# A change to a kernel

A Trainium2 kernel in raw Bass. Each change is traced through the code before it is run; then its result is given, and at the end why.

## The inputs

From the reference program:

~~~python
kernel_name = 'mk_seq_postln_d1_jaxref_r4_702da6'
_drawn_inputs = setup_inputs
def setup_inputs(seed: int=0):
    np.random.seed(seed)
    _w = jnp.asarray
    def _L0_attn_setup():
        import jax, jax.numpy as jnp
        import numpy as np
        B, T, D = (4, 512, 256)
        def ste_sign(x):
            return jax.lax.stop_gradient(jnp.sign(x) - x) + x
        key = jax.random.key(seed)
        kx, kq, kk, kv = jax.random.split(key, 4)
        return {'x': jax.random.normal(kx, (B, T, D), dtype=jnp.float32), 'bv_q': jax.random.normal(kq, (D,), dtype=jnp.float32) * 0.02, 'bv_k': jax.random.normal(kk, (D,), dtype=jnp.float32) * 0.02, 'bv_v': jax.random.normal(kv, (D,), dtype=jnp.float32) * 0.02}
    _L0_attn_in = _L0_attn_setup()
    def _L0_ffn_setup():
        import math
        import jax, jax.numpy as jnp
        import numpy as np
        CAPACITY_FACTOR = 1.25
        key = jax.random.key(seed)
        ks = jax.random.split(key, 5)
        B, S, H, F, E = (4, 1024, 256, 256, 32)
        scale_in = 1.0 / math.sqrt(H)
        scale_mid = 1.0 / math.sqrt(F)
        return {'x': jax.random.normal(ks[0], (B, S, H), dtype=jnp.float32), 'w_router': jax.random.normal(ks[1], (H, E), dtype=jnp.float32) * scale_in, 'w_gate': jax.random.normal(ks[2], (E, H, F), dtype=jnp.float32) * scale_in, 'w_up': jax.random.normal(ks[3], (E, H, F), dtype=jnp.float32) * scale_in, 'w_down': jax.random.normal(ks[4], (E, F, H), dtype=jnp.float32) * scale_mid}
    _L0_ffn_in = _L0_ffn_setup()
    _d = {'L0_attn_x': _L0_attn_in['x'], 'L0_attn_bv_q': _L0_attn_in['bv_q'], 'L0_attn_bv_k': _L0_attn_in['bv_k'], 'L0_attn_bv_v': _L0_attn_in['bv_v'], 'L0_ffn_w_router': _L0_ffn_in['w_router'], 'L0_ffn_w_gate': _L0_ffn_in['w_gate'], 'L0_ffn_w_up': _L0_ffn_in['w_up'], 'L0_ffn_w_down': _L0_ffn_in['w_down']}
    _x0 = _d['L0_attn_x']
    _d['L0_attn_x'] = jax.random.normal(jax.random.fold_in(jax.random.key(seed), 1), (4, 2048, 256), dtype=_x0.dtype)
    del _x0
    return _d
def setup_inputs(seed=0):
    import zlib
    import numpy as np
    out = dict(_drawn_inputs(seed))
    spreads = {}
    factors = {}
    for name, (base, spread) in spreads.items():
        noise = np.random.default_rng([zlib.crc32(name.encode()), seed]).standard_normal(out[name].shape)
        drawn = base * np.exp(spread * noise) if base else spread * noise
        out[name] = jnp.asarray(drawn.astype(out[name].dtype))
    for name, factor in factors.items():
        out[name] = (out[name] * factor).astype(out[name].dtype)
    return out
~~~

## The kernel

This version passes the check below. Parts that the changes do not touch are left out, as marked.

~~~python
from contextlib import ExitStack
import numpy as np
import concourse.bass as bass
from concourse import mybir
ALU = mybir.AluOpType
ACT = mybir.ActivationFunctionType
AX_X = mybir.AxisListType.X
F32 = mybir.dt.float32
F32R = mybir.dt.float32r
BF16 = mybir.dt.bfloat16
U32 = mybir.dt.uint32
P = 128
EPS = 1e-5
MASKED = -30000.0
SKIP = 65536.0
NOBODY = 1 << 20
GT = 4
GQ = GT * P
WRING = 5
SB = 4
PV = SB
SUM = {0: (4, 4), 1: (13, 13), 2: (23, 24), 3: (40, 40)}
STATS = {3: 1, 0: 6, 1: 17, 2: 25}
NORM = {3: (6, 6, 7, 7), 0: (10, 11, 11, 11), 1: (21, 22, 23, 23), 2: (30, 31, 31, 32)}
TURN = {3: 5, 0: 11, 1: 20, 2: 29}
COPY = {3: 9, 0: 14, 1: 23, 2: 33}
ROUTE = {3: 6, 0: 12, 1: 24, 2: 30}
LCOPY = {3: 9, 0: 16, 1: 28, 2: 34}
LTURN = {3: 6, 0: 13, 1: 26, 2: 31}
PICK = {3: 9, 0: 16, 1: 29, 2: 33}
COUNT = {3: 8, 0: 17, 1: 28, 2: 34}
EXPS = {3: 14, 0: 18, 1: 31, 2: 35}
PLACE = {3: 11, 0: 20, 1: 30, 2: 38}
GATE = {3: (14, 15), 0: (18, 19), 1: (30, 30), 2: (37, 39)}
AHEAD = (0, 1)
SIGN = {2: 0, 3: 17, 0: 25, 1: 37}
PREP = {2: 6, 3: 17, 0: 35, 1: 36}
QUERY = {2: 7, 3: 20, 0: 26, 1: 39}
KEY = {1: (1, 3), 2: (8, 10), 3: (24, 24), 0: (31, 33)}
VHIGH = {2: 13, 3: 26, 0: 34, 1: 39}
def kernel_body(nc, x, bv_q, bv_k, bv_v, w_router, w_gate, w_up, w_down, out):
    B, T, D = x.shape
    E, _, F = w_gate.shape
    NT = B * T // P
    NG = T // GQ
    DC, FC = D // P, F // P
    N_TOK = B * T
    CAP = -(-5 * N_TOK // (4 * E))
    ROW = D + 2
    CT = -(-CAP // P)
    CFULL = CAP // P
    CREST = CAP - CFULL * P
    SLOTS = E * CAP
    ZR = 2
    assert NG == 4 and DC == 2 and FC == 2 and NT == 64 and CREST > 0 and E == 32
    STEPS = [(g, j) for g in range(NG) for j in range(GT * g + GT)]
    OFF = [0, 4, 12, 24]
    NS = len(STEPS)
    END = [OFF[g] + GT * g + GT for g in range(NG)]
    U = 4
    assert (E - 4) % U == 0
    out_rows = out.rearrange("b t d -> (b t) d")
    buf = nc.dram_tensor("expert_rows", [SLOTS, ROW], F32)
    buf_rows = buf.ap()
    with ExitStack() as ctx:
        def sb(name, shape, dt):
            return ctx.enter_context(nc.sbuf_tensor(name, shape, dt))
        def sem(name):
            return ctx.enter_context(nc.semaphore(name))
        ps = ctx.enter_context(nc.psum_tensor("ps", [P, 8, 512], F32))
# ... lines 71 to 81 left out
        bv_row = sb("bv_row", [P, D], F32)
        qk_sgn = sb("qk_sgn", [P, DC], F32)
        w_r = sb("w_r", [P, DC, E], F32)
        spare = sb("spare", [P, 1], F32)
        xall = sb("xall", [P, NT, D], F32)
        v_hl = sb("v_hl", [P, 2, T // P, D], F32R)
        sgn = sb("sgn", [P, DC, GT, P], BF16)
        q_t = sb("q_t", [P, NG, DC, GQ], BF16)
        k_t = sb("k_t", [P, DC, T], BF16)
        a_buf = sb("a_buf", [P, 2 * FC * CAP], F32)
        hl_ring = sb("hl_ring", [P, 2, WRING, GQ], F32R)
        res_even = sb("res", [P, GT, D], F32)
        stats = sb("stats", [P, 2, GT, 6], F32)
# ... lines 95 to 97 left out
        alone = sb("alone", [P, 2, GT, D], F32)
        x1_t = sb("x1_t", [P, DC, GQ], F32)
        lg_t = sb("lg_t", [P, P], F32)
        top = sb("top", [P, GT], F32)
        topd = sb("topd", [P, GT], F32)
        hot = sb("hot", [P, 2, GT + 1, E], BF16)
        below = sb("below", [P, GT, E], F32)
        sg = sb("sg", [P, 2, GT, E], F32)
        quot = sb("quot", [P, GT, E], F32)
        pm = sb("pm", [P, GT, E], F32)
        rt = sb("rt", [P, 2, GT], F32)
        slot = sb("slot", [P, 2, GT], U32)
        raw = xall[:, 0:6 * U, :].rearrange("p (s k) f -> p s k f", k=6)
        WK = 5
        w_h, w_l = (v_hl[:, n, 0:WK * 3, :].rearrange("p (s k) f -> p s k f", s=3) for n in range(2))
        r_flat = hl_ring[:, :, :, :].rearrange("p a r t -> p (a r t)")
        XN = DC * 2 * CAP
        x_h, x_l = (r_flat[:, n * 2 * XN:(n + 1) * 2 * XN].rearrange("p (s k t) -> p s k t", s=2, t=2 * CAP)
                    for n in range(2))
        HN = FC * CAP
        act_s = a_buf[:, 0:HN].rearrange("p (k t) -> p k t", k=FC)
        act_h = a_buf[:, HN:2 * HN].rearrange("p (s t) -> p s t", s=2)
        act_r = sb("act_r", [P, 2, 2, CAP + CREST], F32R)
        xs = sb("xs", [P, U, CT, ROW], F32)
        zero = xs[:, 0, :, :].rearrange("p a w -> p (a w)")[:, 0:ZR * ROW]
        RO = CT * ROW
        res_odd = xs[:, :, :, :].rearrange("p s t w -> p (s t w)")[:, RO:RO + GT * D]\
            .rearrange("p (i d) -> p i d", d=D)
        res = (res_even, res_odd)
        z = sb("z", [P, 2, CT, D], F32)
        v_f32 = z[:, :, :, :].rearrange("p a t d -> p (a t) d")[:, 0:GT, :]
        zst = sb("zst", [P, CT, 6], F32)
        zmv = sb("zmv", [P, 2, CT, 2], F32)
        zrs = sb("zrs", [P, 2, 4, CT], F32)
        zq = sb("zq", [P, 5, CT], F32)
        ids = sb("ids", [P, U, CT], U32)
        o_s = alone[:, :, 0:CT, :]
        x_in = [sem(f"x_in{q}") for q in range(NG)]
        bvec_in = sem("bvec_in")
        bv_row_in = sem("bv_row_in")
        w_r_in = sem("w_r_in")
        zero_step = sem("zero_step")
        zero_out = sem("zero_out")
        consts = sem("consts")
        consts_step = sem("consts_step")
        table_ready = sem("table_ready")
        bsgn_ready = sem("bsgn_ready")
        bv_row_ready = sem("bv_row_ready")
        qksgn_ready = sem("qksgn_ready")
        sgn_ready = sem("sgn_ready")
        vs_ready = sem("vs_ready")
        vs_first = sem("vs_first")
        vh_first = sem("vh_first")
        v_first = sem("v_first")
        vh_ready = sem("vh_ready")
        v_ready = sem("v_ready")
        sgn_turned = sem("sgn_turned")
        qt_ready = sem("qt_ready")
        qt_in = sem("qt_in")
        kt_ready = sem("kt_ready")
        scores_ready = sem("scores_ready")
        a_ready = sem("a_ready")
        ah_ready = sem("ah_ready")
        al_ready = sem("al_ready")
        pv_done = sem("pv_done")
        res_ready = sem("res_ready")
        stats_step = sem("stats_step")
        mv_ready = sem("mv_ready")
        rstd_step = sem("rstd_step")
        x1_ready = sem("x1_ready")
        x1_late = sem("x1_late")
        x1_turned = sem("x1_turned")
        x1t_ready = sem("x1t_ready")
        x1t_late = sem("x1t_late")
        lgt_done = sem("lgt_done")
        lgt_ready = sem("lgt_ready")
        logits_done = sem("logits_done")
        route_step = sem("route_step")
        hot_ready = sem("hot_ready")
        below_ready = sem("below_ready")
        sg_ready = sem("sg_ready")
        counts_done = sem("counts_done")
        pos_read = sem("pos_read")
        seen_ready = sem("seen_ready")
        gate_step = sem("gate_step")
        gate_ready = sem("gate_ready")
        slot_ready = sem("slot_ready")
        tok_step = sem("tok_step")
        alone_ready = sem("alone_ready")
        alone_out = [sem(f"alone_out{i}") for i in range(2)]
        scattered = [sem(f"scattered{i}") for i in range(2)]
        raw_in = [sem(f"raw_in{i}") for i in range(U)]
        xs_in = [sem(f"xs_in{i}") for i in range(U)]
        rest_in = [sem(f"rest_in{i}") for i in range(U)]
        xs_turned = sem("xs_turned")
        xh_ready = sem("xh_ready")
        xl_ready = sem("xl_ready")
        wh_ready = sem("wh_ready")
        wl_ready = sem("wl_ready")
        silu_ready = sem("silu_ready")
        pad_ready = sem("pad_ready")
        hp_ready = sem("hp_ready")
        hh_ready = sem("hh_ready")
        hl_ready = sem("hl_ready")
        h_ready = sem("h_ready")
        gu_done = sem("gu_done")
        y_done = sem("y_done")
        z_step = sem("z_step")
        zst_step = sem("zst_step")
        zmv_clear = sem("zmv_clear")
        zmv_ready = sem("zmv_ready")
        zr_step = sem("zr_step")
        zrs_ready = sem("zrs_ready")
        zq_step = sem("zq_step")
        root_ready = sem("root_ready")
        ids_half = sem("ids_half")
        ids_ready = sem("ids_ready")
        os_ready = sem("os_ready")
        os_out = [sem(f"os_out{i}") for i in range(2)]
        def atleast(eng, s, value, settle=False):
            if isinstance(value, int) and value <= 0:
                return
            if settle and not isinstance(value, int):
                value = eng.to_reg(value)
                eng.wait_ge(consts, 10)
            eng.wait_ge(s, value)
        block = ctx.enter_context(nc.Block())
        M0, M1 = 6, 7
        RN = 8
        logits = ps[:, M0, 0:GT * E].rearrange("p (i e) -> p i e", e=E)
        own_pos, over = (ps[:, M0, (GT + n) * E:(GT + n) * E + GT] for n in range(2))
        def x1_by_act(G, tiles):
            return G * GT + (min(tiles, GT // 2) if isinstance(G, int) and G == B * NG - 1 else tiles)
        def tiles_of(e):
            return range(CFULL + e % 2)
        def tiles_to(e):
            return (2 * CFULL + 1) * (e // 2) + CFULL * (e % 2)
        def turned_cols(e):
            return (e % 2) * CAP, (e % 2) * CAP + CAP
        def tile_cols(e, t):
            if t == CFULL:
                return (0, CREST) if e % 2 else (CFULL * P, CAP)
            lo = t * P + (e % 2) * CREST
            return lo, lo + P
        def pair_tile_cols(e, t):
            if t == CFULL:
                return (0, P) if e % 2 else (CFULL * P, CFULL * P + P)
            lo = t * P + (e % 2) * P
            return lo, lo + P
        def own_cols(e):
            return (e % 2) * CREST, (e % 2) * CREST + CAP
        def cols(k):
            g, j = STEPS[k]
            return g, j, max(0, j - GT * g) * P
        @block.sync
        def _(sp):
            def load_x(b, q):
                src = x[b, q * GQ:(q + 1) * GQ, :].rearrange("(i p) d -> p i d", p=P)
                sp.dma_start(xall[:, bass.ds(b * (T // P) + GT * q, GT), :], src).then_inc(x_in[q], 16)
            load_x(0, 0)
# ... lines 258 to 269 left out
            def store_alone(G, par):
                atleast(sp, alone_ready, G + 1)
                dst = out_rows[bass.ds(G * GQ, GQ), :].rearrange("(i p) d -> p i d", p=P)
                sp.dma_start(dst, alone[:, par, :, :]).then_inc(alone_out[par], 16)
            def turn_signs(b, q):
                sp.wait_ge(sgn_ready, b * NG + q + 1)
                sp.wait_ge(scores_ready, (b - 1) * NS + min(NS, OFF[3] + GT * q + GT))
                sp.dma_start(q_t[:, q, :, :].rearrange("p c (i t) -> p (c i) t", t=P),
                             sgn[:, :, :, :].rearrange("p c i d -> p (c i d)"), transpose=True).then_inc(qt_in, 16)
            def next_x(b, q):
                sp.wait_ge(v_ready, (b - 1) * NG + q + 1)
                sp.wait_ge(sgn_ready, (b - 1) * NG + q + 1)
                load_x(b, q)
            for b in range(1, B):
                G = (b - 1) * NG
# ... lines 285 to 301 left out
            def load_raw(e, s):
                for n, w in enumerate((w_gate, w_up, w_down)):
                    sp.dma_start(raw[:, s, 2 * n:2 * n + 2, :],
                                 w[e].rearrange("(c p) f -> p c f", p=P)).then_inc(raw_in[s], 16)
            def load_xs(e):
                rows = buf_rows[e * CAP:e * CAP + CFULL * P, :]
                sp.dma_start(xs[:, e % U, 0:CFULL, :], rows.rearrange("(i p) w -> p i w", p=P))\
                    .then_inc(xs_in[e % U], 16)
            def load_rest(m):
                for h in range(2):
                    e = 2 * m + h
                    sp.dma_start(xs[h * CREST:(h + 1) * CREST, m % U, CFULL, :],
                                 buf_rows[e * CAP + CFULL * P:(e + 1) * CAP, :]).then_inc(rest_in[m % U], 16)
# ... lines 315 to 343 left out
        def _(pool):
# ... lines 345 to 369 left out
            def values_signed(b, q):
                atleast(pool, x_in[q], (b + 1) * 16, settle=True)
                atleast(pool, v_ready, b * NG + q, settle=True)
                g_.tensor_tensor(v_f32, xall[:, bass.ds(b * (T // P) + GT * q, GT), :],
                                 bv_row[:, :].unsqueeze(1).broadcast_to([P, GT, D]), ALU.mult).then_inc(vs_ready, 1)
            def values_low(b, q):
                sl = slice(GT * q, GT * q + GT)
                atleast(pool, vh_ready, b * NG + q + 1, settle=True)
                g_.tensor_tensor(v_hl[:, 1, sl, :], v_f32, v_hl[:, 0, sl, :].bitcast(F32), ALU.subtract)\
                    .then_inc(v_ready, 1)
            def rstd(G, par):
# ... lines 381 to 384 left out
                var = mv[:, :, 1]
                g_.tensor_scalar(small[:, 0, :], var, EPS, None, ALU.add).then_inc(rstd_step, 1)
                g_.tensor_tensor(small[:, 6, :], mv[:, :, 0], mone[:, :], ALU.mult).then_inc(rstd_step, 1)
                atleast(pool, rstd_step, base + 2, settle=True)
                g_.tensor_tensor(small[:, 1, :], small[:, 0, :], mhalf[:, :], ALU.pow).then_inc(rstd_step, 1)
                atleast(pool, rstd_step, base + 3, settle=True)
                g_.tensor_tensor(small[:, 7, :], small[:, 6, :], small[:, 1, :], ALU.mult).then_inc(rstd_step, 1)
                g_.tensor_tensor(small[:, 2, :], var, small[:, 1, :], ALU.mult).then_inc(rstd_step, 1)
                atleast(pool, rstd_step, base + 5, settle=True)
                g_.tensor_tensor(small[:, 3, :], small[:, 2, :], small[:, 1, :], ALU.mult).then_inc(rstd_step, 1)
                atleast(pool, rstd_step, base + 6, settle=True)
                g_.tensor_scalar(small[:, 4, :], small[:, 3, :], EPS / 4, None, ALU.add).then_inc(rstd_step, 1)
                atleast(pool, rstd_step, base + 7, settle=True)
                g_.tensor_tensor(small[:, 5, :], small[:, 4, :], mhalf[:, :], ALU.pow).then_inc(rstd_step, 1)
            def rows_alone(G, half, par):
                atleast(pool, rstd_step, G * RN + RN, settle=True)
                atleast(pool, x1_ready, x1_by_act(G, GT), settle=True)
                atleast(pool, alone_out[par], half * 16, settle=True)
                g_.tensor_tensor(alone[:, par, :, :], xrow[:, par, :, 0:D],
                                 small[:, 5, :].unsqueeze(2).broadcast_to([P, GT, D]), ALU.mult)\
                    .then_inc(alone_ready, 1)
            def token_numbers(G, par):
                g_.tensor_copy(xrow[:, par, :, D + 1].bitcast(U32), tok[:, :]).then_inc(tok_step, 1)
                atleast(pool, tok_step, G * 2 + 1, settle=True)
                g_.tensor_scalar(tok[:, :], tok[:, :], float(GQ), None, ALU.add).then_inc(tok_step, 1)
                atleast(pool, tok_step, G * 2 + 2, settle=True)
            def scatter(G, par):
                atleast(pool, gate_ready, G + 1, settle=True)
                atleast(pool, slot_ready, G + 1, settle=True)
                for i in range(GT):
                    g_.indirect_dma_start(
                        out=buf_rows, out_offset=bass.IndirectOffsetOnAxis(ap=slot[:, par, i:i + 1], axis=0),
                        in_=xrow[:, par, i, :], in_offset=None, bounds_check=SLOTS - 1,
                        oob_is_err=False).then_inc(scattered[par], 16)
            def batch(b, first, last):
                n = b * NG
                if not first:
                    rstd(n - 1, 1)
                    rows_alone(n - 1, 2 * b - 1, 1)
                    token_numbers(n - 1, 1)
                rstd(n, 0)
                values_signed(b, 2)
                values_low(b, 2)
                rows_alone(n, 2 * b, 0)
                token_numbers(n, 0)
                if not first:
                    scatter(n - 1, 1)
                rstd(n + 1, 1)
                values_signed(b, 3)
                if first:
                    pool.wait_ge(zero_out, 16 * (SLOTS // (P * ZR)))
                rows_alone(n + 1, 2 * b, 1)
                token_numbers(n + 1, 1)
                scatter(n, 0)
                rstd(n + 2, 0)
                values_low(b, 3)
                if not last:
                    values_signed(b + 1, 0)
                rows_alone(n + 2, 2 * b + 1, 0)
                token_numbers(n + 2, 0)
                scatter(n + 1, 1)
                if not last:
                    values_low(b + 1, 0)
                    values_signed(b + 1, 1)
                if not last:
                    scatter(n + 2, 0)
                    values_low(b + 1, 1)
            pool.wait_ge(consts, 10)
            pool.wait_ge(bv_row_ready, 1)
            pool.wait_ge(x_in[0], 16)
            g_.tensor_tensor(v_f32[:, 0:1, :], xall[:, 0:1, :], bv_row[:, :].unsqueeze(1), ALU.mult)\
                .then_inc(vs_first, 1)
            g_.tensor_tensor(v_f32[:, 1:GT, :], xall[:, 1:GT, :],
                             bv_row[:, :].unsqueeze(1).broadcast_to([P, GT - 1, D]), ALU.mult).then_inc(vs_ready, 1)
            pool.wait_ge(v_first, 1)
            pool.wait_ge(v_ready, 1)
            values_signed(0, 1)
            values_low(0, 1)
            batch(0, True, False)
            for b in range(1, B - 1):
                batch(b, False, False)
            batch(B - 1, False, True)
            last = (B - 1) * NG
            def numbers(R, n):
                e, p = R * U + n, n % 2
                pool.wait_ge(xs_in[e % U], 16 * (e // U + 1))
                atleast(pool, os_out[p], 16 * (CFULL + p) * (e // 2 - 1))
                g_.tensor_copy(ids[:, e % U, 0:CFULL], xs[:, e % U, 0:CFULL, D + 1].bitcast(U32)).then_inc(ids_half, 1)
                if p == 1:
                    m = e // 2
                    pool.wait_ge(rest_in[m % U], 32 * (m // U + 1))
                    g_.tensor_copy(ids[:, e % U, CFULL:CT], xs[:, m % U, CFULL:CT, D + 1].bitcast(U32))\
                        .then_inc(ids_half, 1)
                pool.wait_ge(ids_half, 3 * (e // 2) + 1 + 2 * p)
                pool.sem_inc(ids_ready, 1)
            def second_rstd(R, n):
                e, p = R * U + n, n % 2
                ct = CFULL + p
                pool.wait_ge(zmv_ready, tiles_to(e + 1))
                g_.tensor_scalar(zrs[:, p, 0, 0:ct], zmv[:, p, 0:ct, 1], EPS / 4, None, ALU.add).then_inc(zr_step, 1)
                g_.tensor_tensor(zrs[:, p, 3, 0:ct], zmv[:, p, 0:ct, 0], mone[:, 0:ct], ALU.mult).then_inc(zr_step, 1)
                pool.wait_ge(zr_step, 3 * e + 2)
                g_.tensor_tensor(zrs[:, p, 1, 0:ct], zrs[:, p, 0, 0:ct], mhalf[:, 0:ct], ALU.pow)\
                    .then_inc(zr_step, 1)
                pool.wait_ge(zr_step, 3 * e + 3)
                g_.tensor_tensor(zrs[:, p, 2, 0:ct], zrs[:, p, 3, 0:ct], zrs[:, p, 1, 0:ct], ALU.mult)\
                    .then_inc(zrs_ready, 1)
            def store(R, n, tiles):
                e, p = R * U + n, n % 2
                pool.wait_ge(ids_ready, e + 1)
                for t in tiles:
                    pool.wait_ge(os_ready, tiles_to(e) + t + 1)
                    g_.indirect_dma_start(
                        out=out_rows, out_offset=bass.IndirectOffsetOnAxis(ap=ids[:, e % U, t:t + 1], axis=0),
                        in_=o_s[:, p, t, :], in_offset=None, bounds_check=N_TOK - 1,
                        oob_is_err=False).then_inc(os_out[p], 16)
            rstd(last + 3, 1)
            scatter(last + 2, 0)
            pool.wait_ge(x1_ready, x1_by_act(last + 3, GT))
            pool.wait_ge(x1_late, GT // 2)
            token_numbers(last + 3, 1)
            scatter(last + 3, 1)
            rows_alone(last + 3, 2 * B - 1, 1)
            def turn(R, n):
                if n >= 3:
                    store(R, n - 3, range(1))
                if n >= 2:
                    second_rstd(R, n - 2)
                numbers(R, n)
                if n >= 3:
                    store(R, n - 3, tiles_of(n - 3)[1:])
# ... lines 516 to 523 left out
            RL = (E - 4) // U
# ... lines 525 to 533 left out
        def _(act):
# ... lines 535 to 537 left out
            def signs(b, q):
                act.wait_ge(x_in[q], (b + 1) * 16)
                if b > 0:
                    atleast(act, qt_in, 16 * ((b - 1) * NG + q))
                atleast(act, sgn_turned, min(b * NG + q, NG))
                s_.activation(sgn[:, :, :, :].rearrange("p c i d -> p i c d"),
                              xall[:, bass.ds(b * (T // P) + GT * q, GT), :].rearrange("p i (c d) -> p i c d", d=P),
                              ACT.Sign)\
                    .then_inc(sgn_ready, 1)
            def values_high(b, q):
                act.wait_ge(vs_ready, b * NG + q + 1)
                atleast(act, pv_done, (b - 1) * NS + OFF[3] + GT * q + GT)
                s_.activation(v_hl[:, 0, GT * q:GT * q + GT, :], v_f32, ACT.Copy).then_inc(vh_ready, 1)
            def weights(b, k):
                g, j, lo = cols(k)
                n = b * NS + k
                act.wait_ge(scores_ready, n + 1)
                atleast(act, pv_done, n - WRING + 1)
                s_.activation(hl_ring[:, 0, k % WRING, lo:GQ], ps[:, k % SB, lo:GQ], ACT.Sigmoid, scale=0.25)\
                    .then_inc(ah_ready, 1)
                s_.activation(ps[:, k % SB, lo:GQ], ps[:, k % SB, lo:GQ], ACT.Sigmoid, scale=0.25)\
                    .then_inc(a_ready, 1)
            def normalise(G, turn, par, tiles=range(GT)):
                act.wait_ge(rstd_step, G * RN + 4)
                atleast(act, scattered[par], turn * 16 * GT)
                for i in tiles:
                    s_.activation(xrow[:, par, i, 0:D], res[par][:, i, :], ACT.Identity,
                                  bias=small[:, 7, i:i + 1], scale=small[:, 1, i:i + 1]).then_inc(x1_ready, 1)
            def copy_x1t(G, chunks=range(DC)):
                act.wait_ge(x1_turned, G + 1)
                atleast(act, lgt_done, G)
                for c in chunks:
                    s_.activation(x1_t[:, c, :], ps[:, M0 + c, :], ACT.Copy).then_inc(x1t_ready, 1)
            def copy_lgt(G):
                act.wait_ge(lgt_done, G + 1)
                atleast(act, logits_done, G)
                s_.activation(lg_t[:, :], ps[:, M0, 0:P], ACT.Copy).then_inc(lgt_ready, 1)
            def gates(G):
                act.wait_ge(below_ready, G + 1)
                atleast(act, gate_ready, G)
                s_.activation(sg[:, 0, :, :], below[:, :, :], ACT.Sigmoid).then_inc(sg_ready, 1)
                s_.activation(sg[:, 1, :, :], below[:, :, :], ACT.Sigmoid, scale=-1.0).then_inc(sg_ready, 1)
            def high_weights(R, n):
                e, s, p = R * U + n, n % U, n % 2
                act.wait_ge(raw_in[s], 48 * (R + n // U + 1))
                atleast(act, y_done, CT * (e - 2))
                atleast(act, wl_ready, e - 2)
                s_.activation(w_h[:, e % 3, :, :], raw[:, s, 0:WK, :], ACT.Copy).then_inc(wh_ready, 1)
# ... lines 586 to 623 left out
            act.wait_ge(qt_ready, 1)
            s_.activation(k_t[:, 0, 0:GQ], q_t[:, 0, 0, :], ACT.Copy, scale=qk_sgn[:, 0:1]).then_inc(kt_ready, 1)
            act.wait_ge(vs_first, 1)
            s_.activation(v_hl[:, 0, 0:1, :], v_f32[:, 0:1, :], ACT.Copy).then_inc(vh_first, 1)
# ... lines 628 to 642 left out
            def high_x(R, n):
                e, p = R * U + n, n % 2
                act.wait_ge(xs_turned, e + 1)
                lo, hi = turned_cols(e)
                atleast(act, gu_done, FC * (e - 2))
                atleast(act, xl_ready, e - 2)
                if p == 0:
                    s_.activation(x_h[:, e // 2 % 2, :, 0:CFULL * P + P], ps[:, 0:DC, 0:CFULL * P + P], ACT.Copy)\
                        .then_inc(xh_ready, 1)
                else:
                    s_.activation(x_h[:, e // 2 % 2, :, hi - CFULL * P:hi], ps[:, 0:DC, 0:CFULL * P], ACT.Copy)\
                        .then_inc(xh_ready, 1)
            def silu(R, n, f):
                e = R * U + n
                act.wait_ge(gu_done, FC * e + f + 1)
                atleast(act, hp_ready if f == 0 else h_ready, e)
                s_.activation(act_s[:, f, :], ps[:, 2 + 2 * f, 0:CAP], ACT.Silu).then_inc(silu_ready, 1)
            def high_hidden(R, n):
                e, p = R * U + n, n % 2
                lo, hi = own_cols(e)
                act.wait_ge(hp_ready, e + 1)
                atleast(act, y_done, (e - 1) * CT)
                s_.activation(act_r[:, p, 0, lo:hi], ps[:, 3, 0:CAP], ACT.Copy).then_inc(hh_ready, 1)
            def second_norm(R, n):
                e, p = R * U + n, n % 2
                act.wait_ge(zrs_ready, e + 1)
                atleast(act, os_out[p], 16 * (CFULL + p) * (e // 2))
                for t in tiles_of(e):
                    s_.activation(o_s[:, p, t, :], z[:, p, t, :], ACT.Identity,
                                  bias=zrs[:, p, 2, t:t + 1], scale=zrs[:, p, 1, t:t + 1]).then_inc(os_ready, 1)
            def turn(R, n, ahead=True):
                if ahead and n >= 1:
                    high_weights(R, n + 1)
                silu(R, n, 0)
                if ahead:
                    high_x(R, n + 1)
                high_hidden(R, n)
                if n >= 2:
                    second_norm(R, n - 2)
                silu(R, n, 1)
            high_x(0, 0)
            turn(0, 0)
            turn(0, 1)
            for par in range(2):
                act.wait_ge(alone_out[par], 16 * B * NG // 2)
            for R in range((E - 4) // U):
                for n in range(2, 2 + U):
                    turn(R, n)
            RL = (E - 4) // U
            turn(RL, 2)
            turn(RL, 3, ahead=False)
            act.wait_ge(table_ready, 2)
            s_.activation(spare[:, :], spare[:, :], ACT.Sqrt).then_inc(table_ready, 1)
            second_norm(RL, 2)
            act.wait_ge(zq_step, 1)
            s_.activation(zq[:, 1, :], zq[:, 0, :], ACT.Sqrt).then_inc(root_ready, 1)
            second_norm(RL, 3)
        @block.tensor
        def _(pe):
            mm = nc.tensor.matmul
            def keep_warm(n, bank=0, moving=q_t[:, 0, 0, :]):
                for _ in range(n):
                    mm(ps[:, bank, 0:moving.shape[-1]], onesb[:, :], moving, start=True, stop=True)
            def scores(b, k):
                g, j, lo = cols(k)
                n = b * NS + k
                if j == 0:
                    if b == 0:
                        pe.wait_ge(qt_ready, g + 1)
                    else:
                        pe.wait_ge(qt_in, 16 * ((b - 1) * NG + g + 1))
                if j == GT * g:
                    pe.wait_ge(kt_ready, DC * (b * NG + g + 1))
                atleast(pe, al_ready, n - SB + 1)
                o = ps[:, k % SB, lo:GQ]
                diag = j >= GT * g
                for c in range(DC):
                    last = mm(o, k_t[:, c, j * P:(j + 1) * P], q_t[:, g, c, lo:GQ],
                              start=(c == 0), stop=(c == DC - 1 and not diag))
                if diag:
                    last = mm(ps[:, k % SB, lo:lo + P], identb[:, :], maskb[:, :], start=False, stop=True)
                last.then_inc(scores_ready, 1)
            def values(b, k):
                g, j, lo = cols(k)
                n = b * NS + k
                r = k % WRING
                if n == 0:
                    pe.wait_ge(v_first, 1)
                elif n == 1 or j == GT * g:
                    pe.wait_ge(v_ready, b * NG + g + 1)
                pe.wait_ge(ah_ready, n + 1)
                pe.wait_ge(al_ready, n + 1)
                for i in range(lo // P, GT):
                    if j == 0 and i % 2 == 0:
                        atleast(pe, res_ready, (b * NG + g - 1) * GT + i + 2)
                    o = ps[:, PV + i // 2, (i % 2) * D:(i % 2 + 1) * D]
                    ah = hl_ring[:, 0, r, i * P:(i + 1) * P]
                    al = hl_ring[:, 1, r, i * P:(i + 1) * P]
                    mm(o, ah, v_hl[:, 0, j, :], start=(j == 0 and i % 2 == 0), stop=False, skip_group_check=True)
                    mm(o, ah, v_hl[:, 1, j, :], start=False, stop=False, skip_group_check=True)
                    last = mm(o, al, v_hl[:, 0, j, :], start=False, stop=(j == GT * g + i), skip_group_check=True)
                last.then_inc(pv_done, 1)
            def turn_signs(b, q):
                n = b * NG + q
                pe.wait_ge(sgn_ready, n + 1)
                o = ps[:, M1, :].bitcast(BF16).rearrange("p (c t) -> p c t", c=DC)
                for c in range(DC):
                    for i in range(GT):
                        last = nc.tensor.transpose(o[:, c, i * P:(i + 1) * P], sgn[:, c, i, :],
                                                   identb[:, :])
                last.then_inc(sgn_turned, 1)
            def turn_x1(G, par):
                for i in range(GT):
                    pe.wait_ge(x1_ready, G * GT + i + 1)
                    for c in range(DC):
                        last = nc.tensor.transpose(ps[:, M0 + c, i * P:(i + 1) * P],
                                                   xrow[:, par, i, c * P:(c + 1) * P], ident[:, :])
                last.then_inc(x1_turned, 1)
            def router(G):
                if G == 0:
                    pe.wait_ge(w_r_in, 16)
                for c in range(DC):
                    if G == B * NG - 1 and c == 1:
                        pe.wait_ge(x1t_late, 1)
                    else:
                        pe.wait_ge(x1t_ready, DC * G + c + 1)
                    for i in range(GT):
                        last = mm(ps[i * E:(i + 1) * E, M0, 0:P], w_r[:, c, :], x1_t[:, c, i * P:(i + 1) * P],
                                  start=(c == 0), stop=(c == DC - 1))
                last.then_inc(lgt_done, 1)
            def turn_logits(G):
                pe.wait_ge(lgt_ready, G + 1)
                nc.tensor.transpose(ps[:, M0, 0:GT * E], lg_t[:, :], ident[:, :]).then_inc(logits_done, 1)
            def counts(G):
                pe.wait_ge(hot_ready, G + 1)
                pe.wait_ge(seen_ready, G + 1)
                rows = hot[:, G % 2, :, :]
                mm(logits, tri[:, :], rows[:, 0:GT, :], start=True, stop=False, skip_group_check=True)
                for h in range(GT - 1):
                    mm(logits[:, h + 1:GT, :], onesb[:, :],
                       rows[:, h, :].unsqueeze(1).broadcast_to([P, GT - 1 - h, E]), start=False, stop=False,
                       skip_group_check=True)
                mm(logits, onesb[:, :], rows[:, GT, :].unsqueeze(1).broadcast_to([P, GT, E]), start=False, stop=True,
                   skip_group_check=True).then_inc(counts_done, 1)
            def batch(b, first, last):
                for k in range(NS):
# ... lines 789 to 801 left out
                    for g in (3, 0, 1, 2):
                        if g == 3 and first:
                            continue
                        G = (b - 1 if g == 3 else b) * NG + g
# ... lines 806 to 831 left out
            G = B * NG - 1
# ... lines 833 to 907 left out
            def turn(R, n, ahead=True):
                gate_up(R, n, 0)
                if ahead:
                    turn_x(R, n + 1)
                if n >= 1:
                    down(R, n - 1)
                gate_up(R, n, 1)
# ... lines 915 to 925 left out
            RL = (E - 4) // U
# ... lines 927 to 930 left out
        def _(dve):
            v_ = nc.vector
            dve.wait_ge(bsgn_ready, 1)
            v_.tensor_tensor(qk_sgn[:, :], bsgn[:, 0, :], bsgn[:, 1, :], ALU.mult).then_inc(qksgn_ready, 1)
            v_.memset(hot[:, 0, GT, :], 0.0).then_inc(seen_ready, 1)
            v_.memset(act_r[:, 0, :, CAP:CAP + CREST].bitcast(F32), 0.0).then_inc(pad_ready, 1)
# ... lines 937 to 939 left out
            def queries(b, q):
                n = b * NG + q
                dve.wait_ge(sgn_turned, n + 1)
                o = ps[:, M1, :].bitcast(BF16).rearrange("p (c t) -> p c t", c=DC)
                v_.tensor_copy(q_t[:, q, :, :], o).then_inc(qt_ready, 1)
            def keys(b, q, c):
                if b == 0:
                    dve.wait_ge(qt_ready, q + 1)
                else:
                    dve.wait_ge(qt_in, 16 * ((b - 1) * NG + q + 1))
                v_.tensor_scalar(k_t[:, c, q * GQ:(q + 1) * GQ], q_t[:, q, c, :], qk_sgn[:, c:c + 1], None, ALU.mult)\
                    .then_inc(kt_ready, 1)
            def low(b, k):
                g, j, lo = cols(k)
                n = b * NS + k
                r = k % WRING
                dve.wait_ge(ah_ready, n + 1)
                dve.wait_ge(a_ready, n + 1)
                atleast(dve, pv_done, n - WRING + 1)
                v_.tensor_tensor(hl_ring[:, 1, r, lo:GQ], ps[:, k % SB, lo:GQ],
                                 hl_ring[:, 0, r, lo:GQ].bitcast(F32), ALU.subtract).then_inc(al_ready, 1)
            def residual(G, i, done, par):
                dve.wait_ge(pv_done, done)
                atleast(dve, x1_ready, (G - 1) * GT)
                v_.tensor_tensor(res[par][:, i:i + 2, :], ps[:, PV + i // 2, :].rearrange("p (i d) -> p i d", d=D),
                                 xall[:, bass.ds(G * GT + i, 2), :], ALU.add).then_inc(res_ready, 2)
            def row_statistics(G, i, par):
                dve.wait_ge(res_ready, G * GT + i + 2)
                for t in (i, i + 1):
                    v_.bn_stats(stats[:, par, t, :], res[par][:, t, :]).then_inc(stats_step, 1)
            def statistics(G, par):
                row_statistics(G, GT - 2, par)
                dve.wait_ge(stats_step, (G + 1) * GT)
                atleast(dve, rstd_step, G * RN, settle=True)
                for i in range(GT):
                    v_.bn_aggr(mv[:, i, :], stats[:, par, i, :]).then_inc(mv_ready, 1)
            SN = 7
            def pick(G, part):
# ... lines 978 to 989 left out
                dve.wait_ge(route_step, base + 2)
                v_.tensor_tensor(logits, logits, iota_d[:, :, :], ALU.mult).then_inc(route_step, 1)
                dve.wait_ge(route_step, base + 3)
                v_.tensor_reduce(topd[:, :], logits, AX_X, ALU.max).then_inc(route_step, 1)
# ... lines 994 to 997 left out
            def place(G, par):
                base = G * SN + 4
                dve.wait_ge(counts_done, G + 1)
                v_.tensor_tensor(pm[:, :, :], hot[:, G % 2, 0:GT, :], logits, ALU.mult).then_inc(pos_read, 1)
                with nc.allow_low_precision("whole numbers up to 64 are exact"):
                    v_.tensor_reduce(hot[:, 1 - G % 2, GT, :], hot[:, G % 2, :, :].rearrange("p i e -> p e i"), AX_X,
# ... lines 1004 to 1006 left out
                dve.wait_ge(route_step, base + 1)
                v_.tensor_scalar(over, own_pos, CAP + 0.5, SKIP, ALU.is_gt, ALU.mult).then_inc(route_step, 1)
                v_.scalar_tensor_tensor(out=rt[:, 0, :], in0=topd[:, :], scalar=-float(CAP), in1=own_pos,
                                        op0=ALU.mult, op1=ALU.add).then_inc(route_step, 1)
                dve.wait_ge(route_step, base + 3)
                v_.scalar_tensor_tensor(out=slot[:, par, :], in0=rt[:, 0, :], scalar=E * CAP - 1.0, in1=over,
                                        op0=ALU.add, op1=ALU.add).then_inc(slot_ready, 1)
            def gate(G, par, part):
                if part == 0:
                    dve.wait_ge(sg_ready, 2 * G + 2)
                    v_.reciprocal(quot[:, :, :], sg[:, 1, :, :]).then_inc(gate_step, 1)
                    dve.wait_ge(gate_step, 3 * G + 1)
                    v_.scalar_tensor_tensor(out=quot[:, :, :], in0=quot[:, :, :], scalar=2.0, in1=sg[:, 0, :, :],
                                            op0=ALU.mult, op1=ALU.mult).then_inc(gate_step, 1)
                    return
                dve.wait_ge(gate_step, 3 * G + 2)
                v_.tensor_reduce(rt[:, 1, :], quot[:, :, :], AX_X, ALU.add).then_inc(gate_step, 1)
                dve.wait_ge(gate_step, 3 * G + 3)
                v_.reciprocal(xrow[:, par, :, D], rt[:, 1, :]).then_inc(gate_ready, 1)
            def place_and_gate(G, par):
# ... lines 1027 to 1029 left out
                dve.wait_ge(counts_done, G + 1)
                v_.tensor_tensor(pm[:, :, :], hot[:, G % 2, 0:GT, :], logits, ALU.mult).then_inc(pos_read, 1)
                dve.wait_ge(gate_step, 3 * G + 1)
                v_.scalar_tensor_tensor(out=quot[:, :, :], in0=quot[:, :, :], scalar=2.0, in1=sg[:, 0, :, :],
                                        op0=ALU.mult, op1=ALU.mult).then_inc(gate_step, 1)
                dve.wait_ge(pos_read, G + 1)
                v_.tensor_reduce(own_pos, pm[:, :, :], AX_X, ALU.add).then_inc(route_step, 1)
                dve.wait_ge(gate_step, 3 * G + 2)
                v_.tensor_reduce(rt[:, 1, :], quot[:, :, :], AX_X, ALU.add).then_inc(gate_step, 1)
                dve.wait_ge(route_step, base + 1)
                v_.tensor_scalar(over, own_pos, CAP + 0.5, SKIP, ALU.is_gt, ALU.mult).then_inc(route_step, 1)
                v_.scalar_tensor_tensor(out=rt[:, 0, :], in0=topd[:, :], scalar=-float(CAP), in1=own_pos,
                                        op0=ALU.mult, op1=ALU.add).then_inc(route_step, 1)
                dve.wait_ge(gate_step, 3 * G + 3)
                v_.reciprocal(xrow[:, par, :, D], rt[:, 1, :]).then_inc(gate_ready, 1)
                dve.wait_ge(route_step, base + 3)
                v_.scalar_tensor_tensor(out=slot[:, par, :], in0=rt[:, 0, :], scalar=E * CAP - 1.0, in1=over,
                                        op0=ALU.add, op1=ALU.add).then_inc(slot_ready, 1)
            def low_weights(R, n):
                e, s, p = R * U + n, n % U, n % 2
                dve.wait_ge(wh_ready, e + 1)
                v_.tensor_tensor(w_l[:, e % 3, :, :], raw[:, s, 0:WK, :], w_h[:, e % 3, :, :].bitcast(F32),
                                 ALU.subtract).then_inc(wl_ready, 1)
            def add_pair(b, g, i):
                residual(b * NG + g, i, b * NS + END[g] - GT + i + 2, g % 2)
                if i > 0:
                    row_statistics(b * NG + g, i - 2, g % 2)
            def batch(b, first, last):
                for k in range(NS):
                    low(b, k)
                    if first and k == 0:
                        dve.wait_ge(vh_ready, 1)
                        v_.tensor_tensor(v_hl[:, 1, 1:GT, :], v_f32[:, 1:GT, :], v_hl[:, 0, 1:GT, :].bitcast(F32),
                                         ALU.subtract).then_inc(v_ready, 1)
                    if first and k == 2:
                        queries(0, 1)
                    for g in range(NG):
                        for i in (0, 2):
                            if k == SUM[g][i // 2]:
                                add_pair(b, g, i)
                            if k + NS == SUM[g][i // 2] and not first:
                                add_pair(b - 1, g, i)
                    for g in (3, 0, 1, 2):
                        if g == 3 and first:
                            continue
                        G = (b - 1 if g == 3 else b) * NG + g
                        if k == STATS[g]:
                            statistics(G, g % 2)
                        if k in (PICK[g], PICK[g] + 1):
                            pick(G, k - PICK[g])
                        if k == PLACE[g]:
                            place(G, g % 2)
                        for part in range(2):
                            if k == GATE[g][part]:
                                gate(G, g % 2, part)
                    for q in range(NG):
                        if first and k == QUERY[q] and q not in AHEAD:
                            queries(0, q)
                        for c in range(DC):
                            if k == (max(KEY[q][c], 3) if first else KEY[q][c]) and not (q == 0 and last):
                                keys(b + 1 if q == 0 else b, q, c)
            queries(0, 0)
            dve.wait_ge(qt_ready, 1)
            v_.tensor_scalar(k_t[:, 1, 0:GQ], q_t[:, 0, 1, :], qk_sgn[:, 1:2], None, ALU.mult).then_inc(kt_ready, 1)
            dve.wait_ge(vh_first, 1)
            v_.tensor_tensor(v_hl[:, 1, 0:1, :], v_f32[:, 0:1, :], v_hl[:, 0, 0:1, :].bitcast(F32), ALU.subtract)\
                .then_inc(v_first, 1)
            dve.wait_ge(vs_ready, 1)
            v_.tensor_copy(v_hl[:, 0, 1:GT, :], v_f32[:, 1:GT, :]).then_inc(vh_ready, 1)
            batch(0, True, False)
            for b in range(1, B - 1):
                batch(b, False, False)
            batch(B - 1, False, True)
            G = B * NG - 1
            add_pair(B - 1, 3, 0)
            add_pair(B - 1, 3, 2)
            statistics(G, 1)
            dve.wait_ge(rstd_step, G * RN + 2 + 1)
            dve.wait_ge(scattered[1], (2 * B - 1) * 16 * GT)
            for i in range(GT // 2, GT):
                v_.tensor_scalar(xrow[:, 1, i, 0:D], res[1][:, i, :], mv[:, i, 0:1], small[:, 1, i:i + 1],
                                 ALU.subtract, ALU.mult).then_inc(x1_late, 1)
            dve.wait_ge(x1_turned, G + 2)
            dve.wait_ge(logits_done, G)
            v_.tensor_copy(x1_t[:, 1, :], ps[:, M0 + 1, :]).then_inc(x1t_late, 1)
            pick(G, 0)
            pick(G, 1)
            place_and_gate(G, 1)
            v_.memset(zmv[:, :, :, :], 0.0).then_inc(zmv_clear, 1)
            dve.wait_ge(zmv_clear, 1)
            dve.wait_ge(scattered[1], 16 * GT * B * NG // 2)
            low_weights(0, 0)
            low_weights(0, 1)
            def low_x(R, n):
                e, p = R * U + n, n % 2
                dve.wait_ge(xh_ready, e + 1)
                atleast(dve, gu_done, FC * (e - 2))
                w = CFULL * P + P if p == 0 else CFULL * P
                lo = 0 if p == 0 else 2 * CAP - w
                v_.tensor_tensor(x_l[:, e // 2 % 2, :, lo:lo + w], ps[:, 0:DC, 0:w],
                                 x_h[:, e // 2 % 2, :, lo:lo + w].bitcast(F32), ALU.subtract).then_inc(xl_ready, 1)
            def hidden(R, n, f):
                e, p = R * U + n, n % 2
                dve.wait_ge(silu_ready, FC * e + f + 1)
                up = ps[:, 3 + 2 * f, 0:CAP]
                if f == 0:
                    v_.tensor_tensor(up, act_s[:, f, :], up, ALU.mult).then_inc(hp_ready, 1)
                else:
                    atleast(dve, y_done, (e - 1) * CT)
                    v_.tensor_tensor(act_h[:, p, :], act_s[:, f, :], up, ALU.mult).then_inc(h_ready, 1)
            def low_hidden(R, n):
                e, p = R * U + n, n % 2
                lo, hi = own_cols(e)
                dve.wait_ge(hh_ready, e + 1)
                v_.tensor_tensor(act_r[:, p, 1, lo:hi], ps[:, 3, 0:CAP], act_r[:, p, 0, lo:hi].bitcast(F32),
                                 ALU.subtract).then_inc(hl_ready, 1)
            def z_statistics(e, t, p):
                dve.wait_ge(z_step, tiles_to(e) + t + 1)
                v_.bn_stats(zst[:, t, :], z[:, p, t, :]).then_inc(zst_step, 1)
            def combine(R, n):
                e, p = R * U + n, n % 2
# ... lines 1151 to 1155 left out
                for t in tiles_of(e):
                    rows = xs[:, m % U if t == CFULL else e % U, t, :]
                    dve.wait_ge(y_done, e * CT + min(CT, t // 2 * 2 + 2))
                    v_.scalar_tensor_tensor(out=z[:, p, t, :], in0=ps[:, 6 + t // 2, (t % 2) * D:(t % 2 + 1) * D],
                                            scalar=rows[:, D:D + 1], in1=rows[:, 0:D],
                                            op0=ALU.mult, op1=ALU.add).then_inc(z_step, 1)
                    if t > 0:
                        z_statistics(e, t - 1, p)
# ... lines 1164 to 1168 left out
            def turn(R, n, ahead=True):
                hidden(R, n, 0)
                if ahead:
                    low_x(R, n + 1)
                if ahead and n >= 1:
                    low_weights(R, n + 1)
                low_hidden(R, n)
                if n >= 1:
                    combine(R, n - 1)
                hidden(R, n, 1)
# ... lines 1179 to 1184 left out
            RL = (E - 4) // U
# ... lines 1186 to 1188 left out
            dve.wait_ge(zmv_ready, tiles_to(E))
            v_.tensor_scalar(zq[:, 0, :], zmv[:, 1, :, 1], EPS / 4, None, ALU.add).then_inc(zq_step, 1)
            dve.wait_ge(root_ready, 1)
            v_.reciprocal(zq[:, 2, :], zq[:, 1, :]).then_inc(zq_step, 1)
            dve.wait_ge(zq_step, 2)
            v_.tensor_tensor(zq[:, 3, :], zq[:, 2, :], zq[:, 0, :], ALU.mult).then_inc(zq_step, 1)
            dve.wait_ge(zq_step, 3)
            v_.scalar_tensor_tensor(out=zq[:, 4, :], in0=zq[:, 3, :], scalar=-0.5, in1=zq[:, 2, :],
                                    op0=ALU.mult, op1=ALU.mult).then_inc(zq_step, 1)
            dve.wait_ge(zq_step, 4)
            v_.scalar_tensor_tensor(out=zrs[:, 1, 1, :], in0=zq[:, 4, :], scalar=1.5, in1=zq[:, 2, :],
                                    op0=ALU.add, op1=ALU.mult).then_inc(zq_step, 1)
            dve.wait_ge(zq_step, 5)
            v_.scalar_tensor_tensor(out=zrs[:, 1, 2, :], in0=zmv[:, 1, :, 0], scalar=-1.0, in1=zrs[:, 1, 1, :],
                                    op0=ALU.mult, op1=ALU.mult).then_inc(zrs_ready, 1)
_INS = ["L0_attn_x", "L0_attn_bv_q", "L0_attn_bv_k", "L0_attn_bv_v", "L0_ffn_w_router", "L0_ffn_w_gate",
        "L0_ffn_w_up", "L0_ffn_w_down"]
_OUTS = [((4, 2048, 256), "float32")]
def kernel(**inputs):
# ... lines 1208 to 1213 left out
    for name in _INS:
        a = _np.ascontiguousarray(inputs[name])
        arrays[f"in_{name}_dram"] = a
        args.append(nc.dram_tensor(f"in_{name}_dram", a.shape, _mybir.dt.from_np(a.dtype), kind="ExternalInput").ap())
    for i, (shape, dtype) in enumerate(_OUTS):
        dt = _mybir.dt.from_np(_np.dtype(dtype))
        args.append(nc.dram_tensor(f"out_{i}_dram", shape, dt, kind="ExternalOutput").ap())
# ... lines 1221 to 1225 left out
~~~

## The check

Each version is built for the chip and then run in the instruction-level simulator with its race detector on. The run must end, and the outputs must be finite and agree with the reference within bounds. A version can fail by a data race, a semaphore race, a deadlock, NaN or inf, wrong values, a read of memory that it has not written, or a refusal by the build. The simulator fills memory that was never written with NaN and refuses most reads of bytes that still belong to an earlier tile. The race detector takes semaphore waits and drains, with what follows from them, as order. Queue order serves between TensorE's matmuls and transposes, except in the row-tile case below; on another engine it does not order a compute instruction's write after an earlier compute instruction's read, whatever the distance. It also counts as data races, when nothing orders them, two engines on one PSUM bank and 32-partition quadrant, reads included; two matmuls from different row tiles of one tiling mode into one bank and quadrant; and two Pool instructions in which different Q7 cores both read or both write the same 16 partitions, the cores being counted from each operand's start partition. A wait on an engine's compute instruction covers its earlier compute instructions. Most reads of SBUF or PSUM bytes last written under another tensor's name are refused, padding included.

## Change 1, to the kernel above

~~~diff
--- before.py
+++ after.py
@@ -454,6 +454,7 @@
             pool.wait_ge(x_in[0], 16)
             g_.tensor_tensor(v_f32[:, 0:1, :], xall[:, 0:1, :], bv_row[:, :].unsqueeze(1), ALU.mult)\
                 .then_inc(vs_first, 1)
+            pool.wait_ge(kt_ready, 1)
             g_.tensor_tensor(v_f32[:, 1:GT, :], xall[:, 1:GT, :],
                              bv_row[:, :].unsqueeze(1).broadcast_to([P, GT - 1, D]), ALU.mult).then_inc(vs_ready, 1)
             pool.wait_ge(v_first, 1)
~~~

### Trace

1. The diff has one hunk, on the Pool queue in the start-up code. Between the tensor_tensor that raises `vs_first` and the tensor_tensor that raises `vs_ready` it puts `pool.wait_ge(kt_ready, 1)`. It touches the semaphore `kt_ready` only. No buffer, bank, shape, index or increment is altered.

2. Who raises `kt_ready`? Three places are printed.
 - ACT start-up: `s_.activation(k_t[:, 0, 0:GQ], q_t[:, 0, 0, :], ACT.Copy, scale=qk_sgn[:, 0:1]).then_inc(kt_ready, 1)`, behind `act.wait_ge(qt_ready, 1)`.
 - DVE start-up: `v_.tensor_scalar(k_t[:, 1, 0:GQ], ...).then_inc(kt_ready, 1)`, behind `dve.wait_ge(qt_ready, 1)`.
 - DVE `keys`, called from `batch`.

3. Who waited on it before? Only PE, in `scores`: `pe.wait_ge(kt_ready, DC * (b * NG + g + 1))`. For b=0, g=0 this is 2, so both start-up increments are required. For g=1 it is 4, which needs the two `keys(0, 1, c)` increments as well. The first of those comes in `batch` at `max(KEY[q][c], 3)` = 3, after `low(0, 3)`, whose `ah_ready` wait of 4 follows scores and thus the value 2. So the third increment cannot stand in for one of the first two at the wait of 2.

4. Can the added wait lie in a cycle? Pool now needs one of the two start-up increments before it issues the `vs_ready` op. Both need `qt_ready` 1, which `queries(0, 0)` raises after `sgn_turned` 1. That comes from PE `turn_signs` after `sgn_ready` 1, from ACT `signs(0, 0)` after `x_in[0]` 16. None of these names `vs_ready`, `vh_ready` or `v_ready`. On ACT the `kt_ready` op stands before `act.wait_ge(vs_first, 1)`. On DVE it stands before `dve.wait_ge(vh_first, 1)` and `dve.wait_ge(vs_ready, 1)`. DVE also waits on `bsgn_ready` at its start, raised in code that is not printed. ACT lines 586 to 623 and DVE lines 937 to 939 are left out and are not guessed at. On the printed lines the wait is reached and met, so no hang is found.

5. Does the delay disturb data? The `vs_ready` op writes `v_f32[:, 1:GT, :]`, while ACT and DVE handle `v_f32[:, 0:1, :]` for `vs_first`. The regions are disjoint, and the op's later readers still wait on `vs_ready` 1. A later start loses no edge, so data order stands as before.

6. Is the value 1 met by one particular increment? The two candidates sit on different engines. Both are released by the same event, `qt_ready` reaching 1. Is the DVE increment ordered after ACT's? Between `queries(0, 0)` and the DVE tensor_scalar there is only `dve.wait_ge(qt_ready, 1)`, and nothing from ACT beyond what `queries` waited for, which is its Sign. Is ACT's ordered after DVE's? ACT waits for `qt_ready`, raised by the copy before the DVE key op, not by the key op itself. The Trainium architecture page of the skill says the engines have their own instruction streams, run in parallel and synchronize only through semaphores. So neither increment precedes the other.

7. Schedule one: ACT ends first, `kt_ready` goes 0 to 1, and Pool passes having seen ACT's key half. Schedule two: DVE ends first, and Pool passes having seen DVE's. The wait of 1 out of two unordered increments establishes no definite order. The check names this case: a wait that different increments can meet. Does an earlier wait on Pool already imply one of them? Before it stand `consts` 10, `bv_row_ready` 1 and `x_in[0]` 16. On the printed lines these mark start-up constants and the load; neither key op is shown to raise them. The question ends in a fault.

8. Is a similar shared semaphore safe elsewhere, for contrast? `vh_ready` is raised by DVE's `tensor_copy` first and by ACT `values_high` later. ACT's second one needs `vs_ready` 2, which Pool issues only after `v_ready` 1, which itself follows DVE's increment. That one is ordered; `kt_ready` at 1 is not.

9. Weighing: there is no data hazard, no change in values and no cycle on the printed lines. The forecast is that the detector reports a semaphore race at `pool.wait_ge(kt_ready, 1)`, since the ACT and DVE increments from start-up can each satisfy it. The ambiguity is present in the code on every schedule.

Verdict before the run: it fails with a semaphore race (chance of passing: 6 in 100).

### Result

The version failed with a semaphore race.

~~~text
SemaphoreRace: Pool (I-542) waits for semaphore $125 kt_ready >= 1, which can be met by DVE (I-8791) (incremented it to 1) and also by Activation (I-2030) (incremented it to 2): on hardware the wait may pass after either.
~~~

## Trying a fix

Steps 6 and 7 found this. In the message, DVE I-8791 raises `kt_ready` $125 to 1 and Activation I-2030 raises it to 2, unordered, so Pool I-542 cannot tell them apart at 1. The wait must count both start-up increments, as PE's does.

~~~diff
--- before.py
+++ after.py
@@ -455,5 +455,5 @@
             g_.tensor_tensor(v_f32[:, 0:1, :], xall[:, 0:1, :], bv_row[:, :].unsqueeze(1), ALU.mult)\
                 .then_inc(vs_first, 1)
-            pool.wait_ge(kt_ready, 1)
+            pool.wait_ge(kt_ready, 2)
             g_.tensor_tensor(v_f32[:, 1:GT, :], xall[:, 1:GT, :],
                              bv_row[:, :].unsqueeze(1).broadcast_to([P, GT - 1, D]), ALU.mult).then_inc(vs_ready, 1)
~~~

At 2 the wait needs both start-up keys. The third increment, `keys(0, 1, 0)` at k = 3, follows `low(0, 3)`, hence scores behind PE's own wait for 2, so it comes after the counted pair. Both start-up keys precede the `vs_first`, `vh_first` and `vs_ready` waits on their queues, so no cycle shows. Small risks are the left-out start-up lines and a second fault hidden by the first. Chance of passing: 95 in 100.

The patched version passed the check.

The run confirms that a wait for both start-up increments removes the race and that the order it adds brings no deadlock; the patched version was not run on a chip. The patch cures the fault. It gives up letting Pool's op start after only one key half, so Pool now waits for the later of ACT and DVE. The patched line is the only printed Pool wait on `kt_ready`, and no other place needs mending.

## Why change 1 failed

A wait for at least a count is definite where each increment that it does not count is ordered after the wait, or after the increments that it counted. The checker's message states the case that breaks this; the check only lists a semaphore race among the failures. Before the change PE's wait of 2 counted both start-up increments, so it was not ambiguous.

By the code a chip would lose no data: the guarded Pool op reads `xall` and `bv_row` and writes `v_f32[:, 1:GT, :]`, and touches neither `k_t` nor `q_t`, so passing after either increment only shifts its start. That was not run on a chip.

The trace in hindsight. The trace's forecast was right. Step 6 decided it, by finding no order between the two start-up increments, and step 7 set out both schedules. Step 3's thresholds recount correctly, 2 for g=0 and 4 for g=1, and its order for the third increment is what makes 2 definite in the patched version too. Step 8's contrast on `vh_ready` holds for `values_high(0, 1)`. One sentence of step 7 is false: "The check names this case: a wait that different increments can meet." The check names a semaphore race but does not describe it so; only the message does. Steps 4 and 7 rested in part on left-out start-up lines; the first result settles that Pool reached the wait and that no earlier wait ordered the two increments, and the pass of the patched version shows that both increments arrive with Pool waiting for them.

To carry over. When a wait is added on an existing semaphore, list every increment that can supply its value. The wait is ambiguous where an increment that it does not count can meet it in place of one that it counted and is ordered neither after the wait nor after the increments that it counted, even where a wait for a larger count on the same semaphore passes.
